# A change to a kernel

A Trainium2 kernel in raw Bass. Each change is traced through the code before it is run; then its result is given, and at the end why.

## The inputs

From the reference program:

~~~python
kernel_name = 'mk_xattn_ffn_d2_seqx_r8_4cc5ed'
~~~

The reference program's inputs, by name, type and shape:

~~~text
x: float32 [32, 128, 128]
ctx_1024: float32 [32, 128, 128]
mask_BxSxS2_ik1: int32 [32, 128, 128]
L0_xattn_Wq: float32 [128, 128]
L0_xattn_Wk: float32 [128, 128]
L0_xattn_Wv: float32 [128, 128]
L0_xattn_Wo: float32 [128, 128]
L0_ffn_W1: float32 [512, 128]
L0_ffn_b1: float32 [512]
L0_ffn_W2: float32 [128, 512]
L0_ffn_b2: float32 [128]
L1_xattn_Wq: float32 [128, 128]
L1_xattn_bq: float32 [128]
L1_xattn_Wk: float32 [32, 128]
L1_xattn_bk: float32 [32]
L1_xattn_Wv: float32 [32, 128]
L1_xattn_bv: float32 [32]
L1_xattn_Wo: float32 [128, 128]
L1_xattn_bo: float32 [128]
L1_xattn_ln_g: float32 [128]
L1_xattn_ln_b: float32 [128]
L1_ffn_wg_red: float32 [16, 128]
L1_ffn_wg: float32 [8, 16]
L1_ffn_w1: float32 [8, 128, 512]
L1_ffn_b1: float32 [8, 512]
L1_ffn_w2: float32 [8, 512, 128]
L1_ffn_b2: float32 [8, 128]
~~~

## The kernel

This version passes the check below. Parts that the changes do not touch are left out, as marked.

~~~python
from contextlib import ExitStack
import numpy as np
import concourse.bass as bass
from concourse import mybir
ALU = mybir.AluOpType
ACT = mybir.ActivationFunctionType
AX = mybir.AxisListType
F32 = mybir.dt.float32
BF16 = mybir.dt.bfloat16
F16 = mybir.dt.float16
I32 = mybir.dt.int32
B, S, D = 32, 128, 128
HEADS, DK = 16, 8
KV1 = 4
FF = 512
FC = FF // 128
EXPERTS, GATE = 8, 16
QUARTERS = 4
HQ = HEADS // QUARTERS
PAIR = 2 * S
PAIRS = B // 2
BODY = 6
AHEAD = 8
START = -4
EARLY = 6
NB = (B - AHEAD) // BODY
# ... lines 27 to 34 stand in the diff
SCALE = float(1.0 / np.sqrt(np.float32(DK)))
MASKED = -float(2.0 ** 100)
LN_EPS = 1e-5
RW = 2 * D + 4
SCORE_AT, TOKEN_AT = 2 * D, 2 * D + 1
TOKENS = B * S
# ... lines 41 to 43 left out
TURNS = 3
BIG_ROUND = 12582912.0
def build(nc, a, out):
    ctx = ExitStack()
    with ctx:
        def sb(name, shape, dt=F32):
            return ctx.enter_context(nc.sbuf_tensor(name, shape, dt))
        sems = {}
        def sem(name):
            if name not in sems:
                sems[name] = ctx.enter_context(nc.semaphore(name))
# ... lines 55 to 63 stand in the diff
        HEADED = bank[5][:, 0:HEADS * HALF]
        QK = bank[6]
        OUTT, OUTP = bank[7][:, 0:128], bank[7][:, 128:256]
        XR = sb("XR", [128, B, RW])
        X = XR[:, :, D:2 * D]
        eye = sb("eye", [128, 128])
        eyeb = sb("eyeb", [128, 128], BF16)
        ones = sb("ones", [128, 128])
        warm = sb("warm", [128, 1])
        negI = sb("negI", [128, 128], BF16)
        upper = sb("upper", [128, 128], BF16)
        cosT = sb("cosT", [128, 128])
        sinT = sb("sinT", [128, 128])
# ... lines 77 to 95 left out
        mask = sb("mask", [128, BODY, 128], BF16)
# ... lines 97 to 101 left out
        xnT = sb("xnT", [128, PAIR])
        shift = sb("shift", [128, 2])
        rotA = [sb(f"rotA{i}", [128, PAIR]) for i in range(2)]
        rotB = [sb(f"rotB{i}", [128, PAIR]) for i in range(2)]
# ... lines 106 to 118 stand in the diff
        onorm = sb("onorm", [128, 128])
        ostat = sb("ostat", [128, 6])
# ... lines 121 to 128 left out
        fxnT = sb("fxnT", [128, 2, PAIR])
        hT = sb("hT", [128, 2, FC, PAIR])
        qred = sb("qred", [128, 2])
        qgam = sb("qgam", [128, 2])
        def carve(tile, *widths):
            flat = tile[:].rearrange("p h s -> p (h s)").bitcast(F32)
# ... lines 135 to 149 stand in the diff
        wgn = sb("wgn", [EXPERTS, 3])
        wgs = sb("wgs", [EXPERTS, 2, GATE])
# ... lines 152 to 155 left out
        spent = P32[:].rearrange("p c n -> p (c n)")
# ... lines 157 to 162 left out
        order = sb("order", [128, B])
        sloti = sb("sloti", [128, B], I32)
# ... lines 165 to 170 stand in the diff
        base = sb("base", [1, BLOCKS], I32)
        ends = sb("ends", [1, EXPERTS], I32)
        expert = sb("expert", [1, BLOCKS], I32)
        before = sb("before", [128, 128], BF16)
        onesb = sb("onesb", [128, 128], BF16)
        rows_d = nc.dram_tensor("expert_rows", [(EXPERTS + 1) * REGION, RW], F32, kind="Internal").ap()
        xd = a["x"].rearrange("b s d -> s b d")
        maskd = a["mask"].rearrange("b q k -> q b k")
        ctxd = a["ctxT"]
# ... lines 180 to 186 stand in the diff
            (W1Q[:], a["W1Q"]), (W1K[:], a["W1K"]), (W1V[:], a["W1V"]), (W1O[:], a["W1O"]),
            (cols[:, 0:4], a["cols"]),
# ... lines 189 to 197 left out
            (M1[:], a["M1"].rearrange("e p n -> p e n")),
            (M2[:], a["M2"].rearrange("e (c p) n -> p e c n", p=128)),
# ... lines 200 to 205 stand in the diff
            step(t, t % BODY)
        def run_early(step, p):
            if isinstance(p, int) and p >= PAIRS - EARLY:
                run(step, p - (PAIRS - EARLY) - AHEAD)
        def body_loop(eng, step, first=-AHEAD):
            for t in range(first, BODY):
# ... lines 212 to 226 left out
        def is_batch(t):
            return not isinstance(t, int) or 0 <= t < B
# ... lines 229 to 232 left out
        def turn(k):
            return k // 2 % 3
        def turns(k):
            return body["i"] + k // BODY + 1
# ... lines 237 to 249 left out
        def _(sp):
# ... lines 251 to 256 left out
            def attention(L):
                T0, P0 = L * B, L * PAIRS
                n_kv = (HEADS, KV1)[L]
                def known(value):
                    return value if isinstance(value, int) else sp.snap(value)
                def load_ctx(k):
                    p, b = pair(k), turn(k)
                    if is_pair(p):
                        read, column = known(p + P0 - 2), known(p * PAIR)
                        sp.wait_ge(sem("v_projected"), count(read))
                        sp.dma_start(ctxT[b][:], ctxd[:, bass.ds(column, PAIR)]).then_inc(sem(f"ctx_loaded{L}{b}"), 16)
                def load_adj(k):
                    p, b = pair(k), turn(k)
                    if is_pair(p):
                        made, row = known(p - 2), known(p * 2)
                        sp.wait_ge(sem("mask_made"), count(made))
                        sp.dma_start(adj[b][:], maskd[:, bass.ds(row, 2), :]).then_inc(sem(f"adj_loaded{b}"), 16)
# ... lines 274 to 297 stand in the diff
                        stack_q(j + 4)
                    else:
# ... lines 300 to 306 left out
            for t in range(-AHEAD, START):
                run(step, t)
                if t == -AHEAD + 1:
                    for dst, src in other_loads:
                        sp.dma_start(dst, src).then_inc(sem("weights_loaded"), 16)
# ... lines 312 to 317 stand in the diff
            sp.wait_ge(sem("zeros_set"), 1)
            sp.dma_start(rows_d[0:DUMMIES * 128, 0:2 * D].rearrange("(n p) w -> p n w", p=128),
                         zero.unsqueeze(1).broadcast_to([128, DUMMIES, 2 * D])).then_inc(sem("rows_blank"), 16)
            sp.dma_start(rows_d[0:DUMMIES * 128, 2 * D:RW], a["tails"][0:DUMMIES * 128]).then_inc(sem("rows_blank"), 16)
            sp.dma_start(blank[:, :, 2 * D:RW], a["tails"][DUMMIES * 128:].rearrange("(e p) w -> p e w", p=128)
                         ).then_inc(sem("tails_loaded"), 16)
            body_loop(sp, attention(1))
            sp.wait_ge(sem("tails_loaded"), 16)
            sp.wait_ge(sem("ends_ready"), 1)
            for e in range(EXPERTS):
                row = sp.value_load(ends[0:1, e:e + 1], min_val=0, max_val=(EXPERTS + 1) * REGION - 128)
                sp.dma_start(rows_d[bass.ds(row, 128), :], blank[:, e, :]).then_inc(sem("rows_blank"), 16)
# ... lines 330 to 342 left out
            rows = {}
# ... lines 344 to 354 left out
        def _(pe):
# ... lines 356 to 364 left out
            def attention(L):
                T0, P0 = L * B, L * PAIRS
                n_kv = (HEADS, KV1)[L]
                m = n_kv * DK
                NORM = (2, 4)[L]
                WQ, WK, WV, WO = ((W0[:, 0, :], W0[:, 2, :], W0[:, 4, :], W0[:, 5, :]) if L == 0 else
                                  (W1Q[:], W1K[:], W1V[:], W1O[:]))
                def xn_transposes(k, t):
                    p = pair(k)
                    if is_pair(p):
# ... lines 375 to 377 left out
                        for b in range(2):
                            mm = nc.tensor.transpose(XNT[:, b * S:(b + 1) * S], xn[:, b, :], eye[:])
                        mm.then_inc(sem("xn_transposed"), 1)
                def project_q(k, half):
                    p = pair(k)
                    if is_pair(p) and half <= 1 - L:
# ... lines 384 to 389 left out
                        mm = nc.tensor.matmul(QK[:, half * PAIR:(half + 1) * PAIR], W0[:, 1, :] if half else WQ, xnT[:],
# ... lines 391 to 393 left out
                def project_k(k, half):
                    p, b = pair(k), turn(k)
                    if is_pair(p) and half <= 1 - L:
# ... lines 397 to 402 left out
                        mm = nc.tensor.matmul(QK[0:m, half * PAIR:(half + 1) * PAIR], W0[:, 3, :] if half else WK, ctxT[b][:],
                                              start=True, stop=True)
                        if half == 1 - L:
                            mm.then_inc(sem("k_projected"), 1)
                def project_v(k, t):
                    p, b = pair(k), turn(k)
                    if is_pair(p):
# ... lines 410 to 412 left out
                        headed_seen(t - 1)
                        for h in range(2):
# ... lines 415 to 480 stand in the diff
                        pe.wait_ge(sem("outs_ready"), t + T0 + 1)
                        headed_seen(t - 1)
                        if k % 2 == 0:
                            pe.wait_ge(sem("v_ready"), pairs_before(pair(k + 4)) + P0 + 1)
                        else:
                            pe.wait_ge(sem("xnT_ready"), pairs_before(pair(k + 7)) + P0 + 1)
                        for n in range(2):
                            mm = nc.tensor.transpose(HEADED[:, n * 128:(n + 1) * 128], outs[:, n, :], eye[:])
                        mm.then_inc(sem("headed"), 1)
                def max_transpose(t):
                    pe.wait_ge(sem("attn_added"), count((t + T0) - 3))
# ... lines 492 to 498 stand in the diff
                        if L == 0:
                            pe.wait_ge(sem("out_norm0"), 2 * t + 2)
                        else:
                            pe.wait_ge(sem("out_centred"), t + 1)
                        pe.wait_ge(sem("outT_ready"), count(t + T0))
                        nc.tensor.transpose(OUTT, (onorm if L == 0 else oln)[:], eye[:]).then_inc(sem("out_transposed"), 1)
                def out_project(t):
                    if is_batch(t):
                        if is_batch(t + 3):
                            pe.wait_ge(sem("negmaxT_ready"), t + T0 + 4)
                        pe.wait_ge(sem("outT_ready"), t + T0 + 1)
                        mm = nc.tensor.matmul(OUTP, oT[:], WO, start=True, stop=True)
                        mm.then_inc(sem("out_projected"), 1)
                def project(j, half):
                    if j % 2 == 0:
                        project_q(j + 6, half)
                    else:
# ... lines 516 to 535 stand in the diff
                        xn_transposes(j + 7, t)
                    out_project(t - 2)
                return step
            def ffn(early):
                def transposes(p, b):
                    if is_pair(p):
                        pe.wait_ge(sem("f_xn_ready"), 2 * p + 2)
                        pe.wait_ge(sem("f_xnT_ready"), count(p - 1))
                        for h in range(2):
                            mm = nc.tensor.transpose(bank[b][:, h * S:(h + 1) * S], fxn[:, b, h, :], eye[:])
                        mm.then_inc(sem("f_transposed"), 1)
                def up(p, b):
                    if is_pair(p):
                        pe.wait_ge(sem("f_xnT_ready"), p + 1)
                        for c in range(FC):
                            if c % 2 == 0:
                                pe.wait_ge(sem("f_relu"), count(FC * (p - 1) + c + 2))
                            mm = nc.tensor.matmul(bank[2 + c // 2][:, c % 2 * PAIR:(c % 2 + 1) * PAIR], F1[:, c * 128:(c + 1) * 128],
# ... lines 554 to 556 left out
                def down(p, b):
                    pe.wait_ge(sem("f_relu"), FC * (p + 1))
                    for h in range(2):
                        pe.wait_ge(sem("f_added"), count(2 * p + h - 1))
                        for c in range(FC):
                            mm = nc.tensor.matmul(bank[(4, 7)[h]][:, 0:128], hT[:, b, c, h * S:(h + 1) * S], F2[:, c, :],
# ... lines 563 to 575 left out
            def gate():
                G = B // 4
                def transposes(g):
# ... lines 579 to 581 left out
                    for h in range(4):
                        mm = nc.tensor.transpose(bank[g % 2][:, h * S:(h + 1) * S], XR[:, 4 * g + h, 0:D], eye[:])
# ... lines 584 to 624 left out
            def experts():
                def step(j, r, turn):
# ... lines 627 to 639 left out
                    if not isinstance(j, int) or 0 <= j < BLOCKS:
# ... lines 641 to 645 left out
                        for c in range(FC):
                            mm = nc.tensor.matmul(bank[4 + r][:, 0:D], bhT[r][:, c * 128:(c + 1) * 128],
# ... lines 648 to 664 left out
        def _(act):
            act.wait_ge(sem("ones_set"), 1)
            nc.scalar.activation(warm[:], ones[:, 0:1], ACT.Exp).then_inc(sem("warm"), 1)
            def attention(L):
                T0, P0 = L * B, L * PAIRS
# ... lines 670 to 675 left out
                def whole(k, which):
                    p = pair(k)
                    if is_pair(p):
                        m = (128, KV1 * DK)[which]
                        nm = "qk"[which]
                        act.wait_ge(sem(f"{nm}_projected"), p + P0 + 1)
                        act.wait_ge(sem(f"{nm}_pieces"), count(3 * (p + P0)))
                        nc.scalar.activation(full[which][0:m, :], QK[0:m, 0:PAIR], ACT.Identity, bias=cols[0:m, which:which + 1]
                                             ).then_inc(sem(f"{nm}_full"), 1)
                def high(k, which):
                    p = pair(k)
                    if is_pair(p):
# ... lines 688 to 694 stand in the diff
                    if is_pair(p):
                        n_kv = (HEADS, KV1)[L]
# ... lines 697 to 713 stand in the diff
                    if is_batch(t):
                        act.wait_ge(sem("negmax_transposed"), t + T0 + 1)
# ... lines 716 to 722 stand in the diff
                        act.wait_ge(sem("out_projected"), count(t + T0))
                        if L == 0:
                            nc.scalar.copy(oT[:], OUTT).then_inc(sem("outT_ready"), 1)
                        else:
                            nc.scalar.activation(oT[:], OUTT, ACT.Identity, bias=cols[:, 3:4], scale=cols[:, 2:3]
                                                 ).then_inc(sem("outT_ready"), 1)
                def normalise(k):
                    p = pair(k)
                    if is_pair(p):
                        act.wait_ge(sem("shifted"), 2 * (p + P0) + 2)
                        act.wait_ge(sem("xn_transposed"), count(p + P0))
                        for i in range(2):
                            x = X[:, 2 * p + i, :] if isinstance(p, int) else X[:, bass.ds(p * 2 + i, 1), :].rearrange("p o d -> p (o d)")
# ... lines 736 to 749 stand in the diff
                        if j % 2 == 0:
# ... lines 751 to 760 stand in the diff
            def ffn(early):
                def evac_xnT(p, b):
                    if is_pair(p):
                        act.wait_ge(sem("f_transposed"), p + 1)
                        act.wait_ge(sem("f_up"), count(2 * (p - 1)))
                        nc.scalar.copy(fxnT[:, b, :], bank[b][:, 0:PAIR]).then_inc(sem("f_xnT_ready"), 1)
                def relus(p, b):
                    if is_pair(p):
                        for c in range(FC):
# ... lines 770 to 781 left out
            def gate():
                G = B // 4
                def normalise(g):
                    t = 4 * g + 3
                    nc.scalar.activation(XR[:, t, 0:D], X[:, t, :], ACT.Identity, bias=mshift[:, t:t + 1], scale=mrstd[:, t:t + 1]
                                         ).then_inc(sem("m_xn_act"), 1)
# ... lines 788 to 829 left out
        def _(pool):
# ... lines 831 to 833 left out
            nc.gpsimd.memset(blank[:], 0.0).then_inc(sem("zeros_set"), 1)
            pool.wait_ge(sem("powers_set"), 3)
            pool.wait_ge(sem("zeros_set"), 1)
# ... lines 837 to 845 left out
            def attention(L):
                T0, P0 = L * B, L * PAIRS
                def whole(k, which):
                    p = pair(k)
                    if is_pair(p):
                        nm = "qk"[which]
# ... lines 852 to 854 left out
                def cut(k, which):
                    p = pair(k)
                    if is_pair(p):
                        nm = "qk"[which]
# ... lines 859 to 883 left out
                def step(t, j):
                    k, which = (j + 4, 1) if j % 2 == 0 else (j + 5, 0)
# ... lines 886 to 889 left out
                    cut(k, which)
# ... lines 891 to 895 left out
                return step
# ... lines 897 to 903 stand in the diff
            nc.gpsimd.tensor_tensor(wgn[:, 1:2], wgn[:, 0:1], powers[0:EXPERTS, 4:5], ALU.pow).then_inc(sem("gate_norm"), 1)
# ... lines 905 to 909 left out
            def ffn_bias(p):
                if is_pair(p):
                    pool.wait_ge(sem("f_xn_ready"), 2 * p + 2)
                    x = X[:, 2 * p:2 * p + 2, :] if isinstance(p, int) else X[:, bass.ds(p * 2, 2), :]
                    nc.gpsimd.tensor_tensor(x, x, rowsb[:, 2:3, :].broadcast_to([128, 2, 128]), ALU.add).then_inc(sem("f_biased"), 1)
# ... lines 915 to 952 left out
        def _(dve):
# ... lines 954 to 958 left out
            heads = Vc[:].rearrange("p b (h e) -> p (b h) e", e=VCOL)
# ... lines 960 to 976 left out
            def attention(L):
                T0, P0 = L * B, L * PAIRS
                n_kv = (HEADS, KV1)[L]
# ... lines 980 to 989 left out
                def rotate(k, which):
# ... lines 991 to 993 left out
                    nm = "qk"[which]
                    dve.wait_ge(sem(f"{nm}_projected"), p + P0 + 1)
                    dve.wait_ge(sem(f"{nm}_full"), count(p + P0))
                    for tab, dst, off in ((cosT, rotA, 0), (sinT, rotB, PAIR)):
                        ins = nc.vector.tensor_tensor(
                            dst[which][:].rearrange("p (b s) -> p b s", b=2),
                            QK[:, off:off + PAIR].rearrange("p (b s) -> p b s", b=2),
                            tab[:].unsqueeze(1).broadcast_to([128, 2, 128]), ALU.mult)
                        ins.then_inc(sem(f"{nm}_rotated"), 1)
                def values(k):
                    p, j = pair(k), k % BODY
# ... lines 1005 to 1011 stand in the diff
                        nc.vector.tensor_tensor(v, src, bias, ALU.add).then_inc(sem("v_ready"), 1)
                def make_mask(k):
                    p = pair(k)
# ... lines 1015 to 1043 stand in the diff
                        dve.wait_ge(sem("headed"), t + T0 + 1)
                        nc.vector.reciprocal(rden[:], headed[:, :, DK:VW].rearrange("p h o -> p (h o)")).then_inc(sem(f"out_norm{L}"), 1)
                def norm_out(t):
                    if is_batch(t):
                        if L == 0:
                            dve.wait_ge(sem("out_transposed"), count(t + T0))
                        dve.wait_ge(sem(f"out_norm{L}"), NORM * t + 1)
                        nc.vector.tensor_tensor(onorm[:].rearrange("p (h d) -> p h d", d=DK), headed[:, :, 0:DK],
                                                rden[:].unsqueeze(2).broadcast_to([128, HEADS, DK]), ALU.mult).then_inc(sem(f"out_norm{L}"), 1)
# ... lines 1053 to 1080 left out
                def step(t, j):
# ... lines 1082 to 1084 left out
                    maxima(t + 2, 0, j + 2)
                    if L:
                        centre_out(t - 2)
                    if j % 2 == 0:
                        x_stats(j + 8)
# ... lines 1090 to 1105 stand in the diff
                        out_stats(t - 1)
                return step
            def ffn(early):
# ... lines 1109 to 1115 left out
                def normalise(p, b):
                    if is_pair(p):
                        dve.wait_ge(sem("f_transposed"), count(p - 1))
                        norm_apply("f_xn_ready", p, 2, x_of(p), fmv[:, b], frstd[:, b], lambda i: fxn[:, b, i, :])
# ... lines 1120 to 1223 left out
            def experts():
# ... lines 1225 to 1243 left out
                nc.vector.tensor_tensor(brest[:], M2b[:], bpieces[:], ALU.subtract).then_inc(sem("bias_cut"), 1)
                dve.wait_ge(sem("bias_cut"), 6)
                nc.vector.tensor_copy(bpieces[32:64], brest[32:64]).then_inc(sem("bias_cut"), 1)
                nc.vector.tensor_copy(bpieces[64:96], brest[64:96]).then_inc(sem("bias_cut"), 1)
                dve.wait_ge(sem("bias_cut"), 8)
                nc.vector.tensor_tensor(brest[64:96], brest[64:96], bpieces[64:96], ALU.subtract).then_inc(sem("bias_cut"), 1)
                dve.wait_ge(sem("bias_cut"), 9)
                nc.vector.tensor_copy(bpieces[64:96], brest[64:96]).then_inc(sem("biases_cut"), 1)
                block_loop(dve, step, -2, BLOCKS)
            step = attention(0)
# ... lines 1254 to 1260 stand in the diff
            dve.wait_ge(sem("weights_loaded"), LOADED)
            dve.wait_ge(sem("zeros_set"), 1)
# ... lines 1263 to 1267 left out
            for i, w in enumerate(FW):
                dve.wait_ge(sem("abs_total"), i + 1)
                nc.vector.tensor_scalar(qgam[:, i:i + 1], bank[i][:, 0:1], 1.0 / (FF * D), 1e-5, ALU.mult, ALU.add).then_inc(sem(f"quant{i}"), 1)
# ... lines 1271 to 1289 left out
            nc.vector.tensor_copy(wgT[:], bank[2][0:GATE, 0:EXPERTS]).then_inc(sem("gate_unitT"), 1)
# ... lines 1291 to 1295 left out
            experts()
def rope_tables():
# ... lines 1298 to 1309 stand in the diff
def by_packed_head():
    order = np.empty(HEADS, np.int64)
# ... lines 1312 to 1326 stand in the diff
    cosT, sinT = rope_tables()
    cols = np.zeros((128, 4), np.float32)
    cols[:, 0] = g["L1_xattn_bq"][order]
    cols[0:32, 1] = g["L1_xattn_bk"][order1]
    cols[:, 2] = g["L1_xattn_ln_g"][packed]
    cols[:, 3] = g["L1_xattn_ln_b"][packed]
    arrays = {
        "x": g["x"], "ctxT": g["ctx_1024"].reshape(B * S, D).T, "mask": g["mask_BxSxS2_ik1"],
# ... lines 1335 to 1341 left out
        "F1": g["L0_ffn_W1"].T, "F1b": g["L0_ffn_b1"].reshape(FC, 128).T, "F2": g["L0_ffn_W2"].T,
        "WG": g["L1_ffn_wg_red"].T, "wg": g["L1_ffn_wg"],
        "rank": (EXPERTS - np.arange(EXPERTS)).astype(np.float32),
        "M1": g["L1_ffn_w1"], "M1b": g["L1_ffn_b1"].reshape(EXPERTS, FC, 128).transpose(2, 0, 1), "M2": g["L1_ffn_w2"], "M2b": g["L1_ffn_b2"],
    }
    blanks = (DUMMIES + EXPERTS) * 128
    tails = np.zeros((blanks, RW - 2 * D), np.float32)
# ... lines 1349 to 1355 stand in the diff
    for name, v in arrays.items():
        v = np.ascontiguousarray(v)
        feeds[f"in_{name}"] = v
        aps[name] = nc.dram_tensor(f"in_{name}", v.shape, mybir.dt.from_np(v.dtype), kind="ExternalInput").ap()
    out = nc.dram_tensor("out_0", (TOKENS + (DUMMIES + EXPERTS) * 128, D), F32, kind="ExternalOutput").ap()
    build(nc, aps, out)
    r = run_bass_kernel_spmd(nc, [feeds], core_ids=[0])
    return r.results[0]["out_0"][0:TOKENS].reshape(B, S, D)
~~~

## The check

Each version is built for the chip and then run in the instruction-level simulator with its race detector on. The run must end, and the outputs must be finite and agree with the reference within bounds. A version can fail by a data race, a semaphore race, a deadlock, NaN or inf, wrong values, a read of memory that it has not written, or a refusal by the build. The simulator fills memory that was never written with NaN and refuses most reads of bytes that still belong to an earlier tile.

## Change 1, to the kernel above

~~~diff
--- before.py
+++ after.py
@@ -27,8 +27,9 @@
 QSLOT = (0, 0, 1, 0, 1, 2)
 KSLOT = (0, 1, 0, 2, 1, 0)
 SLOTS = len(QSLOT)
-TERMS = 96
-ROWS = TERMS + 3
+STRIDE = 8
+MAXROW = SLOTS
+TILE = 64
 VW = DK + 1
 VCOL = 32
 HALF = VCOL // 2
@@ -55,9 +56,10 @@
             return sems[name]
         def count(value):
             return max(value, 0) if isinstance(value, int) else value
-        bank = [ctx.enter_context(nc.psum_tensor(f"bank{i}", [128, 512], F32)) for i in range(8)]
-        SCORE = bank[0:2]
-        SCORET = bank[2:4]
+        SCORE = ctx.enter_context(nc.psum_tensor("score", [128, 2, 512], F32))
+        SCORET = ctx.enter_context(nc.psum_tensor("scoreT", [128, 2, 512], F32))
+        bank = [SCORE[:, 0, :], SCORE[:, 1, :], SCORET[:, 0, :], SCORET[:, 1, :]]
+        bank += [ctx.enter_context(nc.psum_tensor(f"bank{i}", [128, 512], F32)) for i in range(4, 8)]
         PVOUT = bank[4]
         MAXT = bank[7][:, 256:320].bitcast(BF16)
         XNT, VAL = bank[5][:, 0:PAIR], bank[5][:, PAIR:2 * PAIR]
@@ -106,13 +108,13 @@
         full = [sb(f"full{i}", [128, PAIR]) for i in range(2)]
         rest = [sb(f"rest{i}", [128, PAIR]) for i in range(2)]
         piece = [sb(f"piece{i}", [128, 3, PAIR], BF16) for i in range(2)]
-        Qs = [sb(f"Qs{i}", [128, HEADS, PAIR], BF16) for i in range(3)]
-        Ks = [sb(f"Ks{i}", [128, HEADS, PAIR], BF16) for i in range(3)]
+        Qs = [sb(f"Qs{i}", [128, HEADS // 2, PAIR], BF16) for i in range(3)]
+        Ks = [sb(f"Ks{i}", [128, HEADS // 2, PAIR], BF16) for i in range(3)]
         Vc = sb("Vc", [128, BODY, HEADS * VCOL])
-        negmax = sb("negmax", [128, 2, HEADS])
-        negrest = sb("negrest", [128, HEADS])
-        negp = sb("negp", [128, 8, HEADS], BF16)
-        negpT = [sb(f"negpT{i}", [3 * HEADS, 128], BF16) for i in range(2)]
+        negmax = sb("negmax", [128, 2, 2, HEADS // 2])
+        negrest = sb("negrest", [128, 2, HEADS // 2])
+        negp = sb("negp", [128, 2, DK, HEADS // 2], BF16)
+        negpT = [sb(f"negpT{i}", [128, 128], BF16) for i in range(2)]
         P32 = sb("P32", [128, QUARTERS, 512])
         outs = sb("outs", [128, 2, 128])
         rden = sb("rden", [128, HEADS])
@@ -135,15 +137,18 @@
             ends_ = np.cumsum(widths)
             assert ends_[-1] <= flat.shape[1]
             return [flat[:, int(e - w):int(e)] for e, w in zip(ends_, widths)]
-        *W1e, mxT0 = carve(Qs[0], FF, FF, FF, 512)
-        mxT1, brest, bpieces = carve(Qs[1], 512, EXPERTS * 128, EXPERTS * 64)
+        W1e = [sb(f"W1e{i}", [128, FF])[:] for i in range(TURNS)]
+        bhT = [sb(f"bhT{i}", [128, FF])[:] for i in range(TURNS)]
+        XA = [sb(f"XA{i}", [128, D])[:] for i in range(TURNS)]
+        XB = [sb(f"XB{i}", [128, RW - D])[:] for i in range(TURNS)]
+        bxT = [sb(f"bxT{i}", [128, 128])[:] for i in range(TURNS)]
+        by = [sb(f"by{i}", [128, D + 1])[:] for i in range(TURNS)]
+        mxT0, mxT1 = carve(Qs[0], 512, 512)
+        brest, = carve(Qs[1], EXPERTS * 128)
+        bpieces, *b1e = carve(Qs[2], EXPERTS * 64, *[FC] * TURNS)
         brest = brest[0:96, :].rearrange("p (e n) -> p e n", e=EXPERTS)
         bpieces = bpieces[0:96, :].bitcast(BF16).rearrange("p (e n) -> p e n", e=EXPERTS)
         thrice = sb("thrice", [96, 128], BF16)
-        bhT = carve(Ks[0], FF, FF, FF)
-        views = carve(Ks[1], *[D] * TURNS, *[RW - D] * TURNS, *[128] * TURNS, *[D + 1] * TURNS)
-        XA, XB, bxT, by = (views[i * TURNS:(i + 1) * TURNS] for i in range(4))
-        b1e = carve(Ks[2], *[FC] * TURNS)
         mxT = [mxT0, mxT1]
         xrT = [sb(f"xrT{i}", [GATE, 512]) for i in range(2)]
         wgT = sb("wgT", [GATE, EXPERTS])
@@ -165,6 +170,7 @@
         first = sb("first", [128, 3, EXPERTS + 1])
         blank = sb("blank", [128, EXPERTS, RW])
         zero = blank[:, 0, 0:2 * D]
+        nothing = blank[:, 0, 0:PAIR // 2].bitcast(BF16)
         blk = sb("blk", [1, BLOCKS])
         steps = sb("steps", [1, EXPERTS])
         place = sb("place", [1, 3, BLOCKS])
@@ -180,7 +186,6 @@
         first_loads = [
             (eye[:], a["eye"]), (W0[:], a["W0"].rearrange("n e m -> e n m")), (cosT[:], a["cosT"]), (sinT[:], a["sinT"]),
         ]
-        first_loads += [(Ks[i][TERMS:ROWS], a["ones"]) for i in range(3)]
         other_loads = [
             (F1[:], a["F1"]), (F2[:], a["F2"].rearrange("(c p) n -> p c n", p=128)), (wgr[:], a["wg"]),
             (eyeb[:], a["eyeb"]), (negI[:], a["negI"]), (upper[:], a["upper"]),
@@ -200,6 +205,8 @@
         ]
         X_CHUNKS = 4
         FIRST_LOADED, LOADED, EXPERTS_LOADED = 16 * len(first_loads), 16 * len(other_loads), 16 * len(expert_loads)
+        def rows_of(stack, s):
+            return stack[s:s + 15 * STRIDE + 1:STRIDE]
         body = {}
         def run(step, t):
             body["i"] = t // BODY
@@ -274,24 +281,25 @@
                 def stack_q(k):
                     p, b = pair(k), turn(k)
                     if is_pair(p):
-                        read, cut = known(8 * (p + P0 - 2)), known(3 * (p + P0) + 3)
+                        read, cut = known(4 * (p + P0 - 2)), known(3 * (p + P0) + 3)
                         sp.wait_ge(sem("scoresT_ready"), count(read))
                         sp.wait_ge(sem("q_pieces"), cut)
                         for s in range(SLOTS):
-                            sp.dma_start(Qs[b][s * DK:(s + 1) * DK, :, :],
+                            sp.dma_start(rows_of(Qs[b], s),
                                          piece[0][:, QSLOT[s], :]).then_inc(sem(f"q_stacked{L}{b}"), 16)
+                        sp.dma_start(rows_of(Qs[b], MAXROW), nothing).then_inc(sem(f"q_stacked{L}{b}"), 16)
                 def stack_k(k):
                     p, b = pair(k), turn(k)
                     if is_pair(p):
                         cut = known(3 * (p + P0) + 3)
                         sp.wait_ge(sem("k_pieces"), cut)
                         for s in range(SLOTS):
-                            sp.dma_start(Ks[b][s * DK:(s + 1) * DK, 0:n_kv, :],
+                            sp.dma_start(rows_of(Ks[b], s)[:, 0:n_kv // 2, :],
                                          piece[1][0:n_kv * DK, KSLOT[s], :]).then_inc(sem(f"k_stacked{L}{b}"), 16)
                 def max_rows(t, k):
                     if is_batch(t):
                         sp.wait_ge(sem("negmaxT_ready"), t + T0 + 1)
-                        sp.dma_start(Qs[turn(k)][TERMS:ROWS, :, k % 2 * S:(k % 2 + 1) * S],
+                        sp.dma_start(rows_of(Qs[turn(k)], MAXROW)[:, :, k % 2 * S:(k % 2 + 1) * S],
                                      negpT[k % 2][:]).then_inc(sem(f"max_rows{L}{k % 2}"), 16)
                 def step(t, j):
                     if j % 2 == 0:
@@ -312,6 +320,7 @@
                     for c in range(1, X_CHUNKS):
                         load_x_chunk(c)
             sp.wait_ge(sem("stacks_cleared"), 6)
+            sp.wait_ge(sem("zeros_set"), 1)
             body_loop(sp, step, START)
             for dst, src in expert_loads:
                 sp.dma_start(dst, src).then_inc(sem("experts_loaded"), 16)
@@ -415,66 +424,74 @@
                             o = VAL[:, h * 128:h * 128 + m]
                             mm = nc.tensor.matmul(o, ctxT[b][:, h * S:(h + 1) * S], WV, start=True, stop=True)
                         mm.then_inc(sem("v_projected"), 1)
-                def scores(t, c, k):
+                def masks(out, of_stationary, of_moving):
+                    for r in range(2):
+                        nc.tensor.matmul(out[:, r, :].rearrange("p (h n) -> p h n", h=HQ), of_stationary,
+                                         of_moving.unsqueeze(1).broadcast_to([128, HQ, 128]),
+                                         start=True, stop=False, skip_group_check=True)
+                def scores(t, half, k):
                     if not is_batch(t):
                         return
                     pb, tb = turn(k), k % 2
-                    if c == 0:
-                        pe.wait_ge(sem(f"q_stacked{L}{pb}"), 16 * SLOTS * turns(k))
+                    if half == 0:
+                        pe.wait_ge(sem(f"q_stacked{L}{pb}"), 16 * (SLOTS + 1) * turns(k))
                         pe.wait_ge(sem(f"k_stacked{L}{pb}"), 16 * SLOTS * turns(k))
                         if L:
                             pe.wait_ge(sem("mask_made"), pair(k) + 1)
-                    pe.wait_ge(sem("maxima"), count(4 * (t + T0) + c - 1))
-                    o = SCORE[c % 2]
+                    pe.wait_ge(sem("maxima"), count(2 * (t + T0) + half))
                     if L:
-                        nc.tensor.matmul(o[:].rearrange("p (h k) -> p h k", h=HQ), negI[:],
-                                         mask[:, k % BODY, :].unsqueeze(1).broadcast_to([128, HQ, 128]),
-                                         start=True, stop=False, skip_group_check=True)
+                        masks(SCORE, negI[:], mask[:, k % BODY, :])
                     for i in range(HQ):
-                        h = c * HQ + i
-                        kv = h if L == 0 else c
-                        mm = nc.tensor.matmul(o[:, i * 128:(i + 1) * 128], Qs[pb][0:TERMS, h, tb * S:(tb + 1) * S],
-                                              Ks[pb][0:TERMS, kv, tb * S:(tb + 1) * S],
-                                              start=(L == 0), stop=True, skip_group_check=bool(L))
+                        h = half * HQ + i
+                        kv = h if L == 0 else half
+                        for r in range(2):
+                            rows = slice(r * TILE, (r + 1) * TILE)
+                            mm = nc.tensor.matmul(SCORE[:, r, i * 128:(i + 1) * 128], Qs[pb][rows, h, tb * S:(tb + 1) * S],
+                                                  Ks[pb][rows, kv, tb * S:(tb + 1) * S],
+                                                  start=(L == 0), stop=True, skip_group_check=bool(L))
                     mm.then_inc(sem("scores_ready"), 1)
-                def scoresT(t, c, k):
+                def scoresT(t, half, k):
                     if not is_batch(t):
                         return
                     pb, tb = turn(k), k % 2
-                    if c == 0:
+                    if half == 0:
                         pe.wait_ge(sem(f"max_rows{L}{tb}"), 16 * (pair(k) + 1))
-                    pe.wait_ge(sem("exp_done"), count(4 * (t + T0) + c - 1))
-                    o = SCORET[c % 2]
+                    pe.wait_ge(sem("exp_done"), count(2 * (t + T0) + half))
                     if L:
-                        nc.tensor.matmul(o[:].rearrange("p (h q) -> p h q", h=HQ), mask[:, k % BODY, :],
-                                         negI[:].unsqueeze(1).broadcast_to([128, HQ, 128]),
-                                         start=True, stop=False, skip_group_check=True)
-                        mm = nc.tensor.matmul(o[:].rearrange("p (h q) -> p h q", h=HQ), Ks[pb][0:ROWS, c, tb * S:(tb + 1) * S],
-                                              Qs[pb][0:ROWS, c * HQ:(c + 1) * HQ, tb * S:(tb + 1) * S],
-                                              start=False, stop=True, skip_group_check=True)
+                        masks(SCORET, mask[:, k % BODY, :], negI[:])
+                        for r in range(2):
+                            rows = slice(r * TILE, (r + 1) * TILE)
+                            mm = nc.tensor.matmul(SCORET[:, r, :].rearrange("p (h q) -> p h q", h=HQ),
+                                                  Ks[pb][rows, half, tb * S:(tb + 1) * S],
+                                                  Qs[pb][rows, half * HQ:(half + 1) * HQ, tb * S:(tb + 1) * S],
+                                                  start=False, stop=True, skip_group_check=True)
                     else:
                         for i in range(HQ):
-                            h = c * HQ + i
-                            mm = nc.tensor.matmul(o[:, i * 128:(i + 1) * 128], Ks[pb][0:ROWS, h, tb * S:(tb + 1) * S],
-                                                  Qs[pb][0:ROWS, h, tb * S:(tb + 1) * S], start=True, stop=True)
+                            h = half * HQ + i
+                            for r in range(2):
+                                rows = slice(r * TILE, (r + 1) * TILE)
+                                mm = nc.tensor.matmul(SCORET[:, r, i * 128:(i + 1) * 128], Ks[pb][rows, h, tb * S:(tb + 1) * S],
+                                                      Qs[pb][rows, h, tb * S:(tb + 1) * S], start=True, stop=True)
                     mm.then_inc(sem("scoresT_ready"), 1)
                 def pairs_before(p):
                     return min(p, PAIRS - 1) if isinstance(p, int) else p
                 def headed_seen(t):
                     if not isinstance(t, int) or t >= 0:
                         pe.wait_ge(sem(f"out_norm{L}"), NORM * t + 2)
-                def pv(t, c, k):
+                def pv(t, half, k):
                     if not is_batch(t):
                         return
-                    if c == 0:
+                    if half == 0:
                         pe.wait_ge(sem("outs_ready"), count(t + T0))
                         pe.wait_ge(sem("v_ready"), (pair(k) + P0) + 1)
-                    pe.wait_ge(sem("exp_done"), 4 * (t + T0) + c + 1)
-                    for i in range(HQ):
-                        at = (packed_head(c, i) if L == 0 else c) * VCOL - c % 2 * HALF
-                        mm = nc.tensor.matmul(PVOUT[VCOL * i:VCOL * (i + 1), c // 2 * 128:(c // 2 + 1) * 128],
-                                              Vc[:, k % BODY, at:at + VCOL], P32[:, c, i * 128:(i + 1) * 128],
-                                              start=(c % 2 == 0), stop=(c % 2 == 1))
+                    pe.wait_ge(sem("exp_done"), 2 * (t + T0) + half + 1)
+                    for r in range(2):
+                        c = half * 2 + r
+                        for i in range(HQ):
+                            at = (packed_head(c, i) if L == 0 else c) * VCOL - r * HALF
+                            mm = nc.tensor.matmul(PVOUT[VCOL * i:VCOL * (i + 1), half * 128:(half + 1) * 128],
+                                                  Vc[:, k % BODY, at:at + VCOL], P32[:, c, i * 128:(i + 1) * 128],
+                                                  start=(r == 0), stop=(r == 1))
                     mm.then_inc(sem("pv_done"), 1)
                 def regroup(t, k):
                     if is_batch(t):
@@ -492,7 +509,7 @@
                     if is_batch(t):
                         pe.wait_ge(sem("negmax_split"), 4 * (t + T0) + 4)
                         pe.wait_ge(sem("negmaxT_ready"), count(t + T0))
-                        nc.tensor.transpose(MAXT, negp[:].rearrange("p c h -> p (c h)"),
+                        nc.tensor.transpose(MAXT, negp[:].rearrange("p r d h -> p (r d h)"),
                                             eyeb[:]).then_inc(sem("negmax_transposed"), 1)
                 def out_transpose(t):
                     if is_batch(t):
@@ -516,20 +533,16 @@
                         project_k(j + 5, half)
                 def step(t, j):
                     scores(t + 2, 0, j + 2)
+                    pv(t - 1, 1, j - 1)
                     scoresT(t, 0, j)
-                    for c in range(QUARTERS):
-                        pv(t - 1, c, j - 1)
                     project(j, 0)
+                    regroup(t - 1, j - 1)
+                    project(j, 1)
+                    max_transpose(t + 1)
+                    scores(t + 2, 1, j + 2)
+                    pv(t, 0, j)
+                    out_transpose(t - 2)
                     scoresT(t, 1, j)
-                    scores(t + 2, 1, j + 2)
-                    project(j, 1)
-                    scoresT(t, 2, j)
-                    max_transpose(t + 1)
-                    regroup(t - 1, j - 1)
-                    scores(t + 2, 2, j + 2)
-                    scoresT(t, 3, j)
-                    out_transpose(t - 2)
-                    scores(t + 2, 3, j + 2)
                     if j % 2 == 0:
                         project_v(j + 4, t)
                     else:
@@ -688,7 +701,7 @@
                         m = 128 if L == 0 or which == 0 else KV1 * DK
                         nm = "qk"[which]
                         act.wait_ge(sem(f"{nm}_full"), p + P0 + 1)
-                        act.wait_ge(sem(f"{nm}_stacked{L}{turn(k - 2)}"), count(16 * SLOTS * turns(k - 2)))
+                        act.wait_ge(sem(f"{nm}_stacked{L}{turn(k - 2)}"), count(16 * (SLOTS + 1 - which) * turns(k - 2)))
                         nc.scalar.copy(piece[which][0:m, 0, :], full[which][0:m, :]).then_inc(sem(f"{nm}_high"), 1)
                 def values(k):
                     p = pair(k)
@@ -697,17 +710,17 @@
                         src = VAL.rearrange("p (b n) -> p b n", b=2)[:, :, 0:n_kv * DK]
                         j = k % BODY
                         act.wait_ge(sem("v_projected"), p + P0 + 1)
-                        act.wait_ge(sem("pv_done"), count(8 * (p + P0) - 16))
+                        act.wait_ge(sem("pv_done"), count(4 * (p + P0) - 8))
                         nc.scalar.copy(Vc[:, j:j + 2, 0:n_kv * VCOL].rearrange("p b (h e) -> p b h e", e=VCOL)[:, :, :, 0:DK],
                                        src.rearrange("p b (h d) -> p b h d", d=DK)).then_inc(sem("v_ready"), 1)
-                def exps(t, c):
-                    if is_batch(t):
-                        act.wait_ge(sem("scoresT_ready"), 4 * (t + T0) + c + 1)
-                        act.wait_ge(sem("pv_done"), count(4 * (t + T0) + c - 3))
-                        nc.scalar.activation(P32[:, c, :], SCORET[c % 2][:], ACT.Exp, scale=SCALE).then_inc(sem("exp_done"), 1)
+                def exps(t, half):
+                    if is_batch(t):
+                        act.wait_ge(sem("scoresT_ready"), 2 * (t + T0) + half + 1)
+                        act.wait_ge(sem("pv_done"), count(2 * (t + T0) + half - 1))
+                        nc.scalar.activation(P32[:, half * 2:half * 2 + 2, :], SCORET[:], ACT.Exp, scale=SCALE).then_inc(sem("exp_done"), 1)
                 def evac_outs(t):
                     if is_batch(t):
-                        act.wait_ge(sem("pv_done"), 4 * (t + T0) + 4)
+                        act.wait_ge(sem("pv_done"), 2 * (t + T0) + 2)
                         act.wait_ge(sem("headed"), count(t + T0))
                         nc.scalar.copy(outs[:].rearrange("p c q -> p (c q)"), PVOUT[:, 0:256]).then_inc(sem("outs_ready"), 1)
                 def evac_max(t, k):
@@ -716,7 +729,7 @@
                         if is_batch(t - 3):
                             act.wait_ge(sem("out_transposed"), (t + T0) - 2)
                         act.wait_ge(sem(f"max_rows{L}{k % 2}"), count(16 * pair(k)))
-                        nc.scalar.copy(negpT[k % 2][:], MAXT[0:3 * HEADS, :]).then_inc(sem("negmaxT_ready"), 1)
+                        nc.scalar.copy(negpT[k % 2][:], MAXT).then_inc(sem("negmaxT_ready"), 1)
                 def evac_out(t):
                     if is_batch(t):
                         act.wait_ge(sem("out_transposed"), t + T0 + 1)
@@ -736,14 +749,12 @@
                             nc.scalar.activation(xn[:, i, :], x, ACT.Identity, bias=shift[:, i:i + 1], scale=rstd[:, i:i + 1]
                                                  ).then_inc(sem("xn_ready"), 1)
                 def step(t, j):
+                    evac_outs(t - 1)
                     exps(t, 0)
-                    evac_outs(t - 1)
                     if j % 2 == 0:
                         high(j + 4, 1)
                     else:
                         high(j + 5, 0)
-                        normalise(j + 7)
-                    exps(t, 1)
                     evac_max(t + 1, j + 1)
                     evac_out(t - 2)
                     if L:
@@ -751,10 +762,11 @@
                             whole(j + 6, 0)
                         else:
                             whole(j + 5, 1)
-                    exps(t, 2)
+                    exps(t, 1)
+                    if j % 2 == 1:
+                        normalise(j + 7)
                     if L == 0 and j % 2 == 0:
                         values(j + 4)
-                    exps(t, 3)
                     if j % 2 == 1:
                         evac_xnT(j + 7)
                 return step
@@ -897,7 +909,7 @@
             step = attention(0)
             run(step, -AHEAD)
             for i in range(3):
-                nc.gpsimd.memset(Qs[i][0:TERMS], 0.0).then_inc(sem("stacks_cleared"), 1)
+                nc.gpsimd.memset(Qs[i][:], 0.0).then_inc(sem("stacks_cleared"), 1)
             for t in range(-AHEAD + 1, START):
                 run(step, t)
             pool.wait_ge(sem("gate_unit"), 2)
@@ -1005,7 +1017,7 @@
                     if is_pair(p):
                         m = n_kv * DK
                         dve.wait_ge(sem("v_projected"), p + P0 + 1)
-                        dve.wait_ge(sem("pv_done"), count(8 * (p + P0) - 16))
+                        dve.wait_ge(sem("pv_done"), count(4 * (p + P0) - 8))
                         v = Vc[:, j:j + 2, 0:n_kv * VCOL].rearrange("p b (h e) -> p b h e", e=VCOL)[:, :, :, 0:DK]
                         bias = rowsb[:, 0, 0:m].rearrange("p (h d) -> p h d", d=DK).unsqueeze(1).broadcast_to([128, 2, n_kv, DK])
                         src = VAL.rearrange("p (b n) -> p b n", b=2)[:, :, 0:m].rearrange("p b (h d) -> p b h d", d=DK)
@@ -1015,29 +1027,30 @@
                     if not is_pair(p):
                         return
                     dve.wait_ge(sem(f"adj_loaded{turn(k)}"), 16 * turns(k))
-                    dve.wait_ge(sem("scoresT_ready"), count(8 * (p + P0) - 16))
+                    dve.wait_ge(sem("scoresT_ready"), count(4 * (p + P0) - 8))
                     for i in range(2):
                         ins = nc.vector.scalar_tensor_tensor(mask[:, (k + i) % BODY, :], adj[turn(k)][:, i, :], 0.0, upper[:],
                                                              ALU.is_equal, ALU.max)
                     ins.then_inc(sem("mask_made"), 1)
-                def maxima(t, c, k):
-                    if is_batch(t):
-                        dve.wait_ge(sem("scores_ready"), 4 * (t + T0) + c + 1)
-                        nc.vector.tensor_reduce(negmax[:, k % 2, c * HQ:(c + 1) * HQ], SCORE[c % 2][:].rearrange("p (h k) -> p h k", h=HQ),
+                def maxima(t, half, k):
+                    if is_batch(t):
+                        dve.wait_ge(sem("scores_ready"), 2 * (t + T0) + half + 1)
+                        nc.vector.tensor_reduce(negmax[:, k % 2, :, half * HQ:(half + 1) * HQ],
+                                                SCORE[:].rearrange("p r (h k) -> p r h k", h=HQ),
                                                 AX.X, ALU.max, negate=True).then_inc(sem("maxima"), 1)
                 def split_max_high(t, k):
                     if is_batch(t):
-                        dve.wait_ge(sem("maxima"), 4 * (t + T0) + 4)
+                        dve.wait_ge(sem("maxima"), 2 * (t + T0) + 2)
                         dve.wait_ge(sem("negmax_transposed"), count(t + T0))
-                        nc.vector.tensor_copy(negp[:, 0, :], negmax[:, k % 2, :]).then_inc(sem("negmax_split"), 1)
+                        nc.vector.tensor_copy(negp[:, :, 0, :], negmax[:, k % 2]).then_inc(sem("negmax_split"), 1)
                 def split_max_rest(t, k):
                     if is_batch(t):
                         dve.wait_ge(sem("negmax_split"), 4 * (t + T0) + 1)
-                        nm = negmax[:, k % 2, :]
-                        nc.vector.tensor_tensor(negrest[:], nm, negp[:, 0, :], ALU.subtract).then_inc(sem("negmax_split"), 1)
-                        nc.vector.tensor_tensor(negp[:, 1, :], nm, negp[:, 0, :], ALU.subtract).then_inc(sem("negmax_split"), 1)
+                        nm = negmax[:, k % 2]
+                        nc.vector.tensor_tensor(negrest[:], nm, negp[:, :, 0, :], ALU.subtract).then_inc(sem("negmax_split"), 1)
+                        nc.vector.tensor_tensor(negp[:, :, 1, :], nm, negp[:, :, 0, :], ALU.subtract).then_inc(sem("negmax_split"), 1)
                         dve.wait_ge(sem("negmax_split"), 4 * (t + T0) + 3)
-                        nc.vector.tensor_tensor(negp[:, 2, :], negrest[:], negp[:, 1, :], ALU.subtract).then_inc(sem("negmax_split"), 1)
+                        nc.vector.tensor_tensor(negp[:, :, 2, :], negrest[:], negp[:, :, 1, :], ALU.subtract).then_inc(sem("negmax_split"), 1)
                 headed = HEADED.rearrange("p (h e) -> p h e", e=HALF)
                 def denominators(t):
                     if is_batch(t):
@@ -1090,16 +1103,14 @@
                     elif L:
                         values(j + 3)
                         make_mask(j + 3)
-                    maxima(t + 2, 1, j + 2)
+                    denominators(t - 1)
+                    norm_out(t - 1)
                     if L == 0:
                         if j % 2 == 0:
                             rotate(j + 6, 0)
                         else:
                             rotate(j + 5, 1)
-                    denominators(t - 1)
-                    norm_out(t - 1)
-                    maxima(t + 2, 2, j + 2)
-                    maxima(t + 2, 3, j + 2)
+                    maxima(t + 2, 1, j + 2)
                     if L:
                         tile_stats(t - 3)
                     if L:
@@ -1254,7 +1265,7 @@
             dve.wait_ge(sem("x_loaded0"), 16)
             run(step, -AHEAD)
             for i in range(3):
-                nc.vector.memset(Ks[i][0:TERMS], 0.0).then_inc(sem("stacks_cleared"), 1)
+                nc.vector.memset(Ks[i][:], 1.0).then_inc(sem("stacks_cleared"), 1)
             dve.wait_ge(sem("first_loaded"), FIRST_LOADED)
             for t in range(-AHEAD + 1, START):
                 run(step, t)
@@ -1298,12 +1309,12 @@
     inv = (1.0 / np.power(np.float32(10000.0), np.arange(0, DK, 2, dtype=np.float32) / np.float32(DK))).astype(np.float32)
     f = np.outer(np.arange(S, dtype=np.float32), inv).astype(np.float32)
     c, s = np.cos(f).astype(np.float32), np.sin(f).astype(np.float32)
-    cosT = np.zeros((DK, HEADS, S), np.float32)
-    sinT = np.zeros((DK, HEADS, S), np.float32)
+    cosT = np.zeros((2, DK, HEADS // 2, S), np.float32)
+    sinT = np.zeros((2, DK, HEADS // 2, S), np.float32)
     for i in range(DK // 2):
-        cosT[2 * i] = cosT[2 * i + 1] = c[:, i]
-        sinT[2 * i] = -s[:, i]
-        sinT[2 * i + 1] = s[:, i]
+        cosT[:, 2 * i] = cosT[:, 2 * i + 1] = c[:, i]
+        sinT[:, 2 * i] = -s[:, i]
+        sinT[:, 2 * i + 1] = s[:, i]
     return cosT.reshape(128, S), sinT.reshape(128, S)
 def packed_head(c, i):
     return c // 2 * 2 * HQ + i * 2 + c % 2
@@ -1312,15 +1323,15 @@
     for h in range(HEADS):
         order[packed_head(h // HQ, h % HQ)] = h
     return (order[:, None] * DK + np.arange(DK)).reshape(-1)
-def by_component(heads):
-    return np.arange(heads * DK).reshape(heads, DK).T.reshape(-1)
+def by_tile(heads):
+    return np.arange(heads * DK).reshape(2, 2, heads // QUARTERS, DK).transpose(1, 3, 0, 2).reshape(-1)
 def kernel(**inputs):
     import ml_dtypes
     import concourse.bacc as bacc
     from concourse.bass_utils import run_bass_kernel_spmd
     g = {k: np.asarray(v) for k, v in inputs.items()}
-    order = by_component(HEADS)
-    order1 = by_component(KV1)
+    order = by_tile(HEADS)
+    order1 = by_tile(KV1)
     swap = order ^ 1
     packed = by_packed_head()
     wq, wk = g["L0_xattn_Wq"], g["L0_xattn_Wk"]
@@ -1349,7 +1360,6 @@
     tails[:, TOKEN_AT - 2 * D] = (TOKENS + np.arange(blanks, dtype=np.int32)).view(np.float32)
     arrays["tails"] = tails
     arrays["before"] = np.triu(np.ones((128, 128)), 1).astype(ml_dtypes.bfloat16)
-    arrays["ones"] = np.ones((ROWS - TERMS, HEADS, PAIR), ml_dtypes.bfloat16)
     arrays["blk"] = np.arange(BLOCKS, dtype=np.float32)
     nc = bacc.Bacc("TRN2", target_bir_lowering=False, num_devices=1)
     feeds, aps = {}, {}
~~~

### Trace

1. Hunks in order.
 - Constants: `STRIDE = 8`, `MAXROW = 6`, `TILE = 64` replace TERMS and ROWS.
 - PSUM: `SCORE` and `SCORET` become two-bank tensors. `bank[0..3]` are views of them, and banks 4..7 are unchanged.
 - SBUF: Qs/Ks shrink to [128, 8, 256] bf16. negmax, negrest, negp and negpT are reshaped. W1e, bhT, XA, XB, bxT and by get their own space. mxT, brest, bpieces and b1e are carved from Qs.
 - `nothing` is a zero view of `blank`, and the ones load goes.
 - SP: strided stacks, a seventh DMA on `q_stacked`, and a `zeros_set` wait.
 - PE: scores, scoresT and pv work in halves, scores and scoresT with 64-row operands, in a new step order.
 - ACT and DVE: halved exps and maxima, new counts, new order.
 - Memsets: Qs to 0, Ks to 1. Host: `by_tile` and the rope tables.

2. Space. Qs/Ks go from 6×8192 = 49152 to 24576 bytes per partition, a saving of 24576. Added: 6144 + 6144 + 1536 + 1584 + 1536 + 1548 = 18492. Carves: a Qs holds 1024 fp32; 512+512 = 1024, 8×128 = 1024, 512+12 = 524. All fit. PSUM is 2+2+4 = 8 banks.

3. Does the stack layout agree on both sides? `by_tile(16)` puts head half·8+r·4+i, component d, at partition r·64+d·8+half·4+i. `rows_of(stack, s)` names partitions 8g+s, g = 0..15. The flat order of [16,8,256] against 128 source partitions gives source g·8+h, so with g = r·8+d the row is r·64+d·8+s, head h. Tile r's 64 rows hold only its own heads. For L1 K, `by_tile(4)` gives r·16+d·2+half, and dest [16,2,256] takes source g·2+h: the same tile, with kv slot `half` and head c = 2·half+r. The cos/sin tables reshape as (2, DK, 8, S), which matches; `order ^ 1` still swaps d.

4. Max rows. negp is (r d h), so transposed row r·64+d·8+h lands at partition 8(r·8+d)+6, head h. Ks row 6 is 1 from `memset(Ks[i][:], 1.0)`, so d = 0,1,2 add the three pieces. d = 3..7 must be zero. The old transpose already read all 128 columns of negp, but its initialisation is in lines left out and cannot be checked. Row 7 is Qs 0 times Ks 1. Row 6 during scores is zero from `nothing`.

5. Is `nothing` written first? The first stack_q is for pair 0 at t = -4 = START, after `sp.wait_ge(sem("zeros_set"), 1)`. The later tails DMA writes columns 256..259 of blank, while `nothing` reads 0..127: disjoint bytes.

6. q_stacked now gets 7×16 per use. PE waits `16 * (SLOTS + 1) * turns(k)`: 112 for pair 0. ACT high waits SLOTS+1-which, so 7 for q and 6 for k. max_rows follows negmaxT_ready, hence the scores that waited for all seven, so the zero DMA cannot land after it. Reuse of a Qs: stack_q waits 4(p-2), meaning pairs through p-3 are finished. Exact for three buffers.

7. Row tiles in one bank? The Trainium skill's PSUM page says writes from different row tiles into one bank × quadrant collide. Here r = 0 writes `SCORE[:, 0, ...]` and r = 1 `SCORE[:, 1, ...]`, different banks; scoresT does likewise. The mask matmuls use all 128 rows and share row groups with both tiles. The final increment sits on the last matmul, and the TensorE page states that matmuls complete in program order.

8. Accumulation bits. In L1, `masks` starts each bank, then both tiles add with start=False over set bits. In pv, r = 0 starts and r = 1 adds per column quadrant; half 0 is complete before half 1's start clears bits. `at` keeps its value, since r equals c%2.

9. Single-buffered score banks. scores(t,half) waits maxima ≥ 2t+half: every earlier reduction of both banks. scoresT waits exp_done ≥ 2t+half likewise. At t = 5, half 1: 11 each. P32: exps(5,1) waits pv_done ≥ 10, which is pv(4,1). PVOUT: pv(5,0) waits outs_ready ≥ 5.

10. Can the new order close a cycle? For a middle step t:
 - PE pv(t-1,1) needs exp_done 2t from ACT's previous step.
 - ACT evac_outs(t-1) needs pv_done 2t, just issued; exps(t,0) needs scoresT(t,0), issued before any PE wait on it.
 - regroup needs evac_outs(t-1).
 - In L0, DVE norm_out(t-1) needs out_transposed ≥ t, i.e. out_transpose(t-2), which sits after scores(t+2,1). That wait is maxima ≥ 2(t+2)+1, supplied by maxima(t+2,0), earlier on DVE.
 - pv(t,0) needs exps(t,0), earlier on ACT.
 - evac_max(t+1) waits for out_transpose(t-2), reached without it.
 - L1 regroup at odd t needs values(j+3), placed on DVE before denominators and fed by the previous step's project_v.
 - normalise(j+7), moved after exps(t,1), feeds xn_transposes, which come after scoresT(t,1).

 No cycle appears. The splits are not among the printed step lines; the omitted lines before maxima are their only room.

11. Banks 5 and 7. regroup waits v_ready or xnT_ready, and project_v calls headed_seen(t-1), so DVE and ACT reads of bank 5 stay apart from PE. In bank 7, evac_max waits for out_transpose(t-2), and out_project(t-2) waits negmaxT_ready t+2. Both orders survive.

12. Vc and mask slots. L0 values(t+4) replaces batches t-2 and t-1; 4p-8 = 2t covers both. L1 values(t+3) and make_mask replace t-3 and t-2, with 2t-2 the exact number. First trips clamp to 0.

13. Operands. The maxima read is [128,2,4,128] and exps reads [128,2,512]; the skill's advanced page allows one instruction to read several banks. PE operands start at 0 or 64 in both inputs. Step-8 partitions lie in dim 0 of a DMA, where partitions are taken from.

14. Late carving. mxT1 moves onto Qs[0], last read by pair 15's scoresT. The gate's PE transposes come later in PE order, before its evacuation. Whether an omitted line reads unwritten bytes of the now separate expert buffers, or waits on an old count, is not visible.

15. Weighing. Nothing printed fails. The riskiest new access is paired row tiles writing the score banks, closed by the r index choosing a different bank. The residual risk is negp's zero columns and omitted counts. The forecast is a pass.

Verdict before the run: it passes the check (chance of passing: 82 in 100).

### Result

The version passed the check. It also gave the right result on a Trainium2 chip.

## Why change 1 passed

A near version failed with a semaphore race:

~~~text
SemaphoreRace: Activation (I-6378) waits for semaphore $113 q_stacked00 >= 96, which can be met by SP (I-87) (incremented it to 16), SP (I-88) (incremented it to 32), SP (I-89) (incremented it to 48), SP (I-90) (incremented it to 64), SP (I-91) (incremented it to 80), SP (I-92) (incremented it to 96) and also by SP (I-88) (incremented it to 32), SP (I-89) (incremented it to 48), SP (I-90) (incremented it to 64), SP (I-91) (incremented it to 80), SP (I-92) (incremented it to 96), SP (I-93) (incremented it to 112): on hardware the wait may pass after either.
~~~

From that version to this one:

~~~diff
--- before.py
+++ after.py
@@ -426,9 +426,8 @@
                         mm.then_inc(sem("v_projected"), 1)
                 def masks(out, of_stationary, of_moving):
-                    for r, c in ((1, 0), (0, 1), (0, 0), (1, 1)):
-                        rows = slice(r * TILE, (r + 1) * TILE)
-                        nc.tensor.matmul(out[:, c, :].rearrange("p (h n) -> p h n", h=HQ), of_stationary[rows, :],
-                                         of_moving[rows, :].unsqueeze(1).broadcast_to([TILE, HQ, 128]),
-                                         start=(r != c), stop=False, skip_group_check=True)
+                    for r in range(2):
+                        nc.tensor.matmul(out[:, r, :].rearrange("p (h n) -> p h n", h=HQ), of_stationary,
+                                         of_moving.unsqueeze(1).broadcast_to([128, HQ, 128]),
+                                         start=True, stop=False, skip_group_check=True)
                 def scores(t, half, k):
                     if not is_batch(t):
@@ -442,5 +441,5 @@
                     pe.wait_ge(sem("maxima"), count(2 * (t + T0) + half))
                     if L:
-                        masks(SCORE, negI, mask[:, k % BODY, :])
+                        masks(SCORE, negI[:], mask[:, k % BODY, :])
                     for i in range(HQ):
                         h = half * HQ + i
@@ -460,5 +459,5 @@
                     pe.wait_ge(sem("exp_done"), count(2 * (t + T0) + half))
                     if L:
-                        masks(SCORET, mask[:, k % BODY, :], negI)
+                        masks(SCORET, mask[:, k % BODY, :], negI[:])
                         for r in range(2):
                             rows = slice(r * TILE, (r + 1) * TILE)
@@ -703,5 +702,5 @@
                         nm = "qk"[which]
                         act.wait_ge(sem(f"{nm}_full"), p + P0 + 1)
-                        act.wait_ge(sem(f"{nm}_stacked{L}{turn(k - 2)}"), count(16 * SLOTS * turns(k - 2)))
+                        act.wait_ge(sem(f"{nm}_stacked{L}{turn(k - 2)}"), count(16 * (SLOTS + 1 - which) * turns(k - 2)))
                         nc.scalar.copy(piece[which][0:m, 0, :], full[which][0:m, :]).then_inc(sem(f"{nm}_high"), 1)
                 def values(k):
~~~

`stack_q` now issues seven DMAs per stack: six slot copies, plus `rows_of(Qs[b], MAXROW)` from `nothing`. All seven add 16 to `q_stacked{L}{b}`, while `stack_k` still issues six. ACT's `high` then overwrites `piece[which][0:m, 0, :]`, which the slots with `QSLOT` 0 still read.

The wait that protects this is `count(16 * (SLOTS + 1 - which) * turns(k - 2))`: 112 per turn for q and 96 for k.

The near version kept `16 * SLOTS * turns(k - 2)`. Its message shows that wait: `q_stacked00 >= 96`, met by I-87 to I-92 and equally by I-88 to I-93. The Activation wait could therefore pass while the first slot's copy was unfinished. That copy is likely I-87, which reads piece 0.

The rule comes from the message: different sets of increments must not meet one wait, as they can when an increment that the wait did not count is ordered neither after the wait nor after the increments that it counted. The DMA skill page adds that DMAs spread over several engines need not complete in order, even on one queue, and that increments of DMAs in flight mix. At 112 all seven must have arrived. PE's wait of `16 * (SLOTS + 1) * turns(k)` also needs all seven before scores.

Another easy place to break is the two 64-row tiles. The PSUM page forbids them one bank × quadrant at a time, and `SCORE[:, r, ...]` and `SCORET[:, r, ...]` give each its own bank.

The trace in hindsight. The forecast was right. Step 6 decided it: it counted seven increments for q and six for k, and matched both the PE and the ACT waits. Step 7 closed the bank risk.

Step 10 has a false number: "norm_out(t-1) needs out_transposed ≥ t". The wait `count(t + T0)`, called with t-1, asks for t-1 in layer 0. The transpose it names, `out_transpose(t-2)`, is the right one. Step 12's "First trips clamp to 0" holds only in layer 0: in layer 1 `P0` is 16, so at p = 0 the `values` and `make_mask` waits ask for 4·16 - 8 = 56.

Steps 4 and 14 rested on left-out lines: the zero columns of `negp` and the waits around the expert buffers. The pass shows that neither fails in the simulator, and the chip result was right too. The pass also settles the deadlock doubt of step 10 for this program.

To carry over. When a change adds a DMA to a group that shares a semaphore, recount every wait on it, including the engine that overwrites the source, and treat the sister group separately if its count did not change.
